# A change to a kernel

A Trainium2 kernel in raw Bass. Each change is traced through the code before it is run; then its result is given, and at the end why.

## The inputs

From the reference program:

~~~python
kernel_name = 'mk_seq_postln_d2_jaxref_r8_1ad02a'
~~~

The reference program's inputs, by name, type and shape:

~~~text
L0_attn_x: float32 [4, 512, 256]
L0_attn_Wq: float32 [256, 256]
L0_attn_Wk: float32 [256, 256]
L0_attn_Wv: float32 [256, 256]
L0_attn_Wo: float32 [256, 256]
L0_attn_Wb: float32 [256, 16]
L0_ffn_amp_w: float32 [256, 256]
L0_ffn_amp_b: float32 [256]
L0_ffn_ph_w: float32 [256, 256]
L0_ffn_ph_b: float32 [256]
L0_ffn_ent_w: float32 [2, 256, 1024]
L0_ffn_ent_b: float32 [2, 1024]
L0_ffn_ent_pw: float32 [2, 1024, 256]
L0_ffn_ent_pb: float32 [2, 256]
L0_ffn_path_w: float32 [2, 2, 256, 256]
L0_ffn_path_b: float32 [2, 2, 256]
L0_ffn_phase: float32 [2, 2, 256]
L0_ffn_ln3_g: float32 [2, 256]
L0_ffn_ln3_b: float32 [2, 256]
L0_ffn_ln4_g: float32 [2, 256]
L0_ffn_ln4_b: float32 [2, 256]
L1_attn_c_attn_w: float32 [288, 256]
L1_attn_c_attn_b: float32 [288]
L1_attn_c_proj_w: float32 [256, 256]
L1_attn_c_proj_b: float32 [256]
L1_ffn_Wg: float32 [256, 8]
L1_ffn_W: float32 [8, 256, 256]
L1_ffn_b: float32 [8, 256]
~~~

## The kernel

This version passes the check below. Parts that the changes do not touch are left out, as marked.

~~~python
import itertools
from contextlib import ExitStack
import numpy as np
import concourse.bass as bass
from concourse import mybir
ALU = mybir.AluOpType
ACT = mybir.ActivationFunctionType
AX = mybir.AxisListType
F32 = mybir.dt.float32
BF16 = mybir.dt.bfloat16
I32 = mybir.dt.int32
P = 128
B, N, D, H = 4, 512, 256, 16
HD = D // H
# ... lines 15 to 18 left out
NG = NT // G4
HG = H // 4
CH = 16
# ... lines 22 to 32 left out
    def sem(name):
        held.append(nc.alloc_semaphore(prefix + name))
        return held[-1]
    return sem
def bcast(ap, dims):
    return bass.AP(tensor=ap.tensor, offset=ap.offset, ap=[list(ap.ap[0])] + [list(d) for d in dims])
def rows_bcast(dram, offset, n):
    return bass.AP(tensor=dram.tensor, offset=dram.offset + offset, ap=[[0, P], [1, n]])
def idle_products(nc, g, bank, n):
    for _ in range(n):
        nc.tensor.matmul(g.ps[:, bank, 3 * P:4 * P], g.idf[:, :], g.idf[:, :], start=True, stop=True)
def idle_row_products(nc, g, bank0, col, n=1):
    for _ in range(n):
        for j in range(4):
            r = slice(SLOT * j, SLOT * j + SLOT)
            nc.tensor.matmul(g.ps[:, bank0 + j, col:col + P], g.idf[r, :], g.idf[r, :], start=True, stop=True)
def idle_column_products(nc, g, bank, col, n=1):
    for _ in range(n):
        for j in range(4):
            r = slice(SLOT * j, SLOT * j + SLOT)
            nc.tensor.matmul(g.ps[r, bank, col:col + P], g.idf[:, r], g.idf[:, :], start=True, stop=True)
def heads_stored(eng, g, i):
    eng.wait_ge(g.q_st[i], 16 * NG // 2)
    eng.wait_ge(g.k_st[i], 16 * 4 * NG // 2)
def phase_qkv(nc, g):
    with ExitStack() as ctx:
        sb = lambda n, s, d=F32: ctx.enter_context(nc.sbuf_tensor(n, s, d))
        sem = semaphores(nc, ctx, "")
        WC = 3 * D + H
# ... lines 62 to 64 left out
        g.beta = sb("beta", [P, NT, H])
        AT = [g.kt_or_probs[:, HG * NT * P:], w_xT[:, 0:4 * 2 * D], g.rows32k[:, 0:4 * 2 * D], g.rows32k[:, 4 * 2 * D:8 * 2 * D]]
# ... lines 67 to 69 left out
        qp = sb("q_slot_rows", [P, G4, H, 32])
        QKT = [g.rows32k[:, 8 * 2 * D:].rearrange("p (x b i) -> p x b i", x=8, b=B), sb("q_kb_T", [P, 8, B, P])]
        cosT, sinT = sb("rope_cos", [P, NT, HD]), sb("rope_sin", [P, NT, HD])
        ss = sb("k_sumsq", [P, G4, H])
# ... lines 74 to 85 left out
        def store_heads(eng, q, x, r0, n):
            eng.dma_start(g.heads_d[x, r0:r0 + n].rearrange("p (x b n) -> p (x b) n", x=HG, b=B)[:, :, q * P:(q + 1) * P],
                          QKT[q % 2][r0:r0 + n, 4 * x:4 * x + 4, :, :].rearrange("p x b n -> p (x b) n")).then_inc((g.q_st, g.k_st)[x][q % 2], 16)
        def gram_rows(copy, q, j):
            return copy(AT[q].rearrange("p (f k j m) -> p j k f m", f=2, k=G4 * HG, j=4)[:, j, :, :, :], ps[:, j, :].rearrange("p (k f m) -> p k f m", f=2, m=CH))
        def store_gram(eng, q):
            dst = bass.AP(tensor=g.gram_d.tensor, offset=g.gram_d.offset + q * G4 * D, ap=[[2 * NT * D, P], [NT * D, 2], [1, G4 * D]])
            eng.dma_start(dst, AT[q].rearrange("p (f n) -> p f n", f=2)).then_inc(g.gram_st[q], 16)
        @block.sync
        def _(sp):
# ... lines 96 to 98 left out
            sp.dma_start(g.idf[:, :], g.ident_d).then_inc(ld_i, 16)
# ... lines 100 to 105 left out
            for q in range(NG):
                if q == LAST:
# ... lines 108 to 113 left out
                    for b in range(B):
                        for hf in range(2):
                            src = bass.AP(tensor=g.beta_d.tensor, offset=(R * b + CH * hf) * NT * H, ap=[[H, NT], [NT * H, CH], [1, H]])
                            p0 = 2 * NT * b + hf
                            sp.dma_start(g.bl[p0:p0 + 2 * NT - 1:2, :, :], src).then_inc(g.bl_ok, 16)
# ... lines 119 to 124 left out
        def _(act):
# ... lines 126 to 145 left out
            def exp(q):
                be = g.beta[:, q * G4:(q + 1) * G4, :]
                act.wait_ge(v_sb, (q + 1) * G4)
                nc.scalar.activation(be, be, ACT.Exp, scale=-1.0).then_inc(bexp, 1)
# ... lines 150 to 189 left out
        def sines(engine, q, h):
            qv, t2v = rope_views(q)
            for lo, hi in ((0, 8), (8, 0)):
                sv = bcast(sinT[:, q * G4:(q + 1) * G4, lo:lo + 8], [[HD, G4], [0, H], [1, 8]])
                engine.tensor_tensor(t2v[:, :, h:h + H, lo:lo + 8], qv[:, :, h:h + H, hi:hi + 8], sv, ALU.mult).then_inc(sin_ok, 1)
        def key_rows(eng, engine, q):
            gs = slice(q * G4, (q + 1) * G4)
            eng.wait_ge(rs_ok, 2 * q + 2)
            eng.wait_ge(rot_ok, 2 * q + 1)
            kv = qk[:, q % 2 * G4:q % 2 * G4 + G4, D:].rearrange("p c (h e) -> p c h e", e=HD)
            engine.tensor_tensor(g.KBP[:, gs, :, 0:HD], kv, bcast(ss[:, :, :], [[H, G4], [1, H], [0, HD]]), ALU.mult).then_inc(kn_ok, 1)
            eng.wait_ge(kn_ok, q + 1)
            eng.wait_ge(beta_ok, 2 * q + 2)
            engine.tensor_tensor(g.KBP[:, gs, :, HD:2 * HD], g.KBP[:, gs, :, 0:HD], bcast(g.beta[:, gs, :], [[H, G4], [1, H], [0, HD]]), ALU.mult).then_inc(kb_ok, 1)
        @block.vector
        def _(dve):
# ... lines 206 to 208 left out
            def evac(c):
                dve.wait_ge(v_ps, c + 1)
                nc.vector.tensor_copy(g.VK[:, c, :, 0:HD], ps[:, 4 + c % 2, 0:D].rearrange("p (h e) -> p h e", h=H))
                nc.vector.tensor_copy(g.beta[:, c, :], ps[:, 4 + c % 2, D:D + H]).then_inc(v_sb, 1)
# ... lines 213 to 218 left out
            def cosines_and_sums(q):
# ... lines 220 to 224 left out
                cv = bcast(cosT[:, q * G4:(q + 1) * G4, :], [[HD, G4], [0, 2 * H], [1, HD]])
# ... lines 226 to 230 left out
                if q == LAST:
                    dve.wait_ge(ss_ok, q + 1)
                    sines(nc.vector, q, H)
# ... lines 234 to 274 left out
        def _(pool):
            pool.wait_ge(ld_c, 32)
            for q in range(NG):
# ... lines 278 to 283 left out
                if q < LAST:
                    pool.wait_ge(ss_ok, q + 1)
                    sines(nc.gpsimd, q, H)
                    key_rows(pool, nc.gpsimd, q)
        @block.tensor
        def _(pe):
            pe.wait_ge(ld_i, 16)
            def xpose(c):
                if c % G4 == 0:
                    pe.wait_ge(ld_x[c // G4], 16 * B)
                if c >= 2:
                    pe.wait_ge(xT_sb, c - 1)
                for k in range(KD):
                    last = nc.tensor.transpose(ps[:, c % 2, k * P:(k + 1) * P], g.X[:, c, k * P:(k + 1) * P], g.idf[:, :])
                last.then_inc(xT_ps, 1)
            def project(c):
                pe.wait_ge(xT_sb, c + 1)
                if c == 0:
                    pe.wait_ge(ld_w, 64)
                if c >= 2:
                    pe.wait_ge(qk_sb, c - 1)
                    pe.wait_ge(v_sb, c - 1)
                for k in range(KD):
                    last = nc.tensor.matmul(ps[:, 2 + c % 2, :], xT[:, c % G4, k, :], w[:, k, 0:2 * D], start=(k == 0), stop=(k == KD - 1))
                last.then_inc(qk_ps, 1)
                for k in range(KD):
                    last = nc.tensor.matmul(ps[:, 4 + c % 2, 0:D + H], xT[:, c % G4, k, :], w[:, k, 2 * D:], start=(k == 0), stop=(k == KD - 1))
                last.then_inc(v_ps, 1)
            def q_heads(c):
                pe.wait_ge(rot_ok, 2 * (c // G4 + 1))
                if c >= 1:
                    pe.wait_ge(qt_sb, c)
                for x in range(HG):
                    last = nc.tensor.transpose(ps[:, 7, x * P:(x + 1) * P], qp[:, c % G4, 4 * x:4 * x + 4, :].rearrange("p h e -> p (h e)"), g.idf[:, :])
                last.then_inc(qT_ps, 1)
            def k_heads(c):
                pe.wait_ge(kb_ok, c // G4 + 1)
                if c >= 1:
                    pe.wait_ge(kk_sb, 2 * c)
                for x in range(HG):
                    last = nc.tensor.transpose(ps[:, 6, x * P:(x + 1) * P], g.KBP[:, c, 4 * x:4 * x + 4, :].rearrange("p h e -> p (h e)"), g.idf[:, :])
                last.then_inc(kT_ps, 1)
            def gram(q):
                pe.wait_ge(kk_sb, 2 * G4 * (q + 1))
                if q == 0:
                    pe.wait_ge(xT_sb, NT)
                    pe.wait_ge(qk_sb, NT)
                else:
                    pe.wait_ge(at_ok[0], 4 * q)
                for c in range(G4):
                    for x in range(HG):
                        o = (HG * c + x) * R
                        for b in range(B):
                            for j in range(4):
                                kt = g.KT[SLOT * j:SLOT * j + HD, x, G4 * q + c, R * b:R * b + R]
                                last = nc.tensor.matmul(ps[R * b:R * b + R, j, o:o + R], kt, kt, start=True, stop=True)
                last.then_inc(gram_ps, 1)
            xpose(0)
            for c in range(NT + KLAG):
                if c + 1 < NT:
                    xpose(c + 1)
                if c < NT:
                    project(c)
                if c == NT + 3:
                    k_heads(c - KLAG)
                    gram(c - NT - 1)
                if QLAG <= c < NT + QLAG:
                    q_heads(c - QLAG)
                if KLAG <= c and c != NT + 3:
                    k_heads(c - KLAG)
                if c in (NT + 1, NT + 2):
                    gram(c - NT - 1)
            gram(LAST)
def phase_delta(nc, g, OT):
    ps = g.ps
    UW = g.KT
    NV, NB2 = 4, 2 * NT
    with ExitStack() as both:
        sb = lambda n, s, d=F32: both.enter_context(nc.sbuf_tensor(n, s, d))
        VA = g.VK[:, :, :, :].rearrange("p c h e -> p (c h e)")[:, 0:NV * 2 * N].rearrange("p (v f j q b e) -> p v f j q b e", v=NV, f=2, j=4, q=2, b=B)
        VC = sb("v_new_and_ones", [P, 2, H, 2 * HD])
        IS = sb("eye_and_state", [P, 2, 2, B, HD])
        eye, own = sb("slot_eye_and_minus_one", [P, HD + 1]), sb("own_columns", [P, 2, B * HD])
        delta_blocks(nc, g, ps, UW, VC, IS, eye, own)
        delta_scan(nc, g, ps, UW, VA, VC, IS, eye, own, NV, NB2, OT)
def delta_blocks(nc, g, ps, UW, VC, IS, eye, own):
# ... lines 370 to 388 stand in the diff
        def load_blocks(eng, b0):
            for c0, c1 in ((0, NT - G4), (NT - G4, NT)):
                for q in range(c0 // G4, c1 // G4):
                    eng.wait_ge(g.gram_st[q], 16)
                for b in (b0, b0 + 1):
                    for hf in range(2):
                        p0 = 2 * NT * b + hf
                        src = bass.AP(tensor=g.gram_d.tensor, offset=g.gram_d.offset + ((R * b + CH * hf) * 2 + hf) * NT * D + c0 * D, ap=[[D, c1 - c0], [2 * NT * D, CH], [1, D]])
                        eng.dma_start(L[p0 + 2 * c0:p0 + 2 * c1 - 1:2, :, :, :].rearrange("p j h i -> p j (h i)"), src).then_inc(l_ok, 16)
        def load_inverse(eng, n, hf):
            x, t = n // NT4, n % NT4
            eng.wait_ge(td_zero, BUF[n] + 1)
            if BEFORE[n] is not None:
                eng.wait_ge(uw_ps, 2 * BEFORE[n] + 2)
            eng.wait_ge(inv_st, 16 * (x + 1))
            for b in range(B):
                r0, p0 = R * b + CH * hf, 2 * NT * b + 8 * t + hf
                src = bass.AP(tensor=g.inv_d.tensor, offset=(x * P + p0) * CH * P, ap=[[P, CH], [2 * CH * P, 4], [1, P]])
                eng.dma_start(TD[BUF[n]][r0:r0 + CH, :, 2 * b + hf, :, :].rearrange("p c h i -> p c (h i)"), src).then_inc(td_ld[BUF[n]], 16)
        def uw_copied(pe, u):
            if u < NP:
                pe.wait_ge(uw_ok[1], u + 1)
            elif u % 2:
                pe.wait_ge(uw_ok[1], NP + (u - NP + 1) // 2)
            else:
                pe.wait_ge(uw_ok[0], (u - NP) // 2 + 1)
        @block.tensor
        def _(pe):
            for u in range(2 * NP):
                n, x = u // 2, u // NP
                if u % 2 == 0:
                    pe.wait_ge(td_ld[BUF[n]], 16 * 2 * B * ROUND[n])
                if u >= 4:
                    uw_copied(pe, u - 4)
                for cc in range(2):
                    for q in range(2):
                        for j in range(4):
                            last = nc.tensor.matmul(ps[SLOT * j:SLOT * j + SLOT, u % 4, (2 * cc + q) * P:(2 * cc + q + 1) * P],
                                                    g.VK[:, u % NP * 2 + cc, 4 * (2 * x + q) + j, :], TD[BUF[n]][:, u % 2 * 2 + cc, :, 4 * q + j, :], start=True, stop=True)
                last.then_inc(uw_ps, 1)
            idle_products(nc, g, 7, 12)
        @block.vector
        def _(dve):
# ... lines 432 to 455 stand in the diff
        @block.scalar
        def _(act):
# ... lines 458 to 463 stand in the diff
                act.wait_ge(uw_ps, u + 1)
                uw_rows(nc.scalar.copy, u).then_inc(uw_ok[1], 1)
                if u in (1, 3):
                    load_inverse(act, u // 2 + 2, 1)
            for n in (4, 5, 6):
                load_inverse(act, n, 1)
            for u in range(NP + 1, 2 * NP, 2):
                act.wait_ge(uw_ps, u + 1)
                uw_rows(nc.scalar.copy, u).then_inc(uw_ok[1], 1)
                if u == NP + 1:
                    load_inverse(act, 7, 1)
        @block.gpsimd
        def _(pool):
            for i in range(2):
                heads_stored(pool, g, i)
            nc.gpsimd.memset(T[:, :, :, :, :], 0.0).then_inc(t_init, 1)
            pool.wait_ge(t_init, 1)
# ... lines 481 to 494 stand in the diff
            for i in range(2):
                heads_stored(sp, g, i)
            load_blocks(sp, 0)
# ... lines 498 to 504 stand in the diff
            sp.wait_ge(ld, 32)
def delta_scan(nc, g, ps, UW, VA, VC, IS, eye, own, NV, NB2, OT):
    with ExitStack() as ctx:
        sem = semaphores(nc, ctx, "")
        mask_ld, ones_ok = sem("mask_loaded"), sem("ones_rows")
        g.maskq = g.forever.enter_context(nc.sbuf_tensor("mask_q_rows", [P, N], F32, side="right"))
        g.QS, g.KS = (g.ring.enter_context(nc.sbuf_tensor(n, [P, g.NS, HG, N], F32, side="right")) for n in ("q_heads", "kb_heads"))
        is_ok, vn_ps, vn_ok, su_ps = ([sem(f"{n}{f}") for f in range(2)] for n in ("eye_and_state", "v_new_psum", "v_new_rows", "state_psum"))
        vc_ok, vc_out = sem("v_new_chunk"), [sem(f"v_new_stored{i}") for i in range(2)]
        ctx.enter_context(g.ring)
        side = lambda n, s, d=F32: g.ring.enter_context(nc.sbuf_tensor(f"l0_{n}", s, d, side="right"))
        PT = g.kt_or_probs[:, :].rearrange("p (v j n) -> p v j n", v=2, j=4)
        att = Attention(nc, g, ctx, "l0", OT, lambda b, gq: g.QS[:, b % g.NS, gq, :], lambda b, gq: g.KS[:, b % g.NS, gq, :], True, 0,
                        lambda b, kb, h: g.VN[:, b, kb, 32 * h:32 * h + 32], PT, side)
        block = ctx.enter_context(nc.Block())
        WB = B * HD
        @block.tensor
        def _(pe):
            for s in range(NB2):
                c = s // 2
                for f in range(2):
                    if s:
                        pe.wait_ge(is_ok[f], s)
                    for q in range(2):
                        for j in range(4):
                            r = slice(SLOT * j, SLOT * j + SLOT)
                            last = nc.tensor.matmul(ps[:, 4 * f + j, WB * q:WB * (q + 1)], UW[r, 2 * f + q, c, :], IS[r, f, q, :, :].rearrange("p b e -> p (b e)"), start=True, stop=True)
                    last.then_inc(vn_ps[f], 1)
                if s + 1 < NB2:
                    for f in range(2):
                        if f == 1:
                            idle_column_products(nc, g, 1, 0, 2)
                        pe.wait_ge(vn_ok[f], s + 1)
                        for q in range(2):
                            for j in range(4):
                                last = nc.tensor.matmul(ps[SLOT * j:SLOT * j + SLOT, 4 * f, 2 * WB + WB * q:2 * WB + WB * (q + 1)], g.KBP[:, c, 4 * (2 * f + q) + j, :],
                                                        VA[:, s % NV, f, j, q, :, :].rearrange("p b e -> p (b e)"), start=True, stop=True)
                        last.then_inc(su_ps[f], 1)
            pe.wait_ge(vn_ok[1], NB2)
            def rows_stored():
                for i in range(2):
                    pe.wait_ge(vc_out[i], 16 * B * NT // 2)
            att.tensor(pe, rows_stored)
        @block.vector
        def _(dve):
            def state(s, f):
                dve.wait_ge(su_ps[f], s)
                if s > 1:
                    dve.wait_ge(is_ok[f], s - 1)
                st = IS[:, f, :, :, :].rearrange("p q b e -> p (q b e)")
                nc.vector.scalar_tensor_tensor(out=st, in0=ps[:, 4 * f, 2 * WB:4 * WB], scalar=eye[:, HD:HD + 1], in1=st, op0=ALU.mult, op1=ALU.add).then_inc(is_ok[f], 1)
            for s in range(NB2):
                for f in range(2):
                    if s:
                        state(s, f)
                for f in range(2):
                    dve.wait_ge(vn_ps[f], s + 1)
                    if s >= NV:
                        dve.wait_ge(vc_ok, B * ((s - NV) // 2 + 1))
                    nc.vector.tensor_tensor(VA[:, s % NV, f, :, :, :, :].rearrange("p j q b e -> p j q (b e)"), ps[:, 4 * f:4 * f + 4, 0:2 * WB].rearrange("p j (q n) -> p j q n", q=2),
                                            bcast(own[:, s % 2, :], [[0, 4], [0, 2], [1, WB]]), ALU.mult).then_inc(vn_ok[f], 1)
            dve.wait_ge(mask_ld, 16)
            att.vector(dve)
        @block.scalar
        def _(act):
            att.scalar(act)
        @block.gpsimd
        def _(pool):
            def chunk(c):
                for f in range(2):
                    pool.wait_ge(vn_ok[f], 2 * c + 2)
                if c >= 2:
                    pool.wait_ge(vc_out[c % 2], 16 * B * (c // 2))
                for b in range(B):
                    r = slice(R * b, R * b + R)
                    out = VC[r, c % 2, :, 0:HD].rearrange("p (f q j) e -> p f j q e", f=2, q=2)
                    for f in range(2):
                        v0, v1 = (VA[r, (2 * c + i) % NV, f, :, :, b, :] for i in range(2))
                        last = nc.gpsimd.tensor_tensor(out[:, f, :, :, :], v0, v1, ALU.add)
                        if f == 1:
# ... lines 585 to 644 left out
def load_heads(eng, g, b):
    eng.dma_start(g.QS[:, b % g.NS, :, :], g.heads_d[0].rearrange("p (x b n) -> p x b n", x=HG, b=B)[:, :, b, :]).then_inc(g.heads_ld[b], 16)
    for j in range(4):
        load_keys(eng, g, b, j)
def load_queries(eng, g, b, x):
    eng.dma_start(g.QS[:, b % g.NS, x, :], g.heads_d[0].rearrange("p (x b n) -> p x b n", x=HG, b=B)[:, x, b, :]).then_inc(g.heads_ld[b], 16)
def load_keys(eng, g, b, j):
    r = slice(SLOT * j + HD, SLOT * j + 2 * HD)
    eng.dma_start(g.KS[r, b % g.NS, :, :], g.heads_d[1, r].rearrange("p (x b n) -> p x b n", x=HG, b=B)[:, :, b, :]).then_inc(g.heads_ld[b], 16)
def phase_attention(nc, g, name, OT, QT, KT, streamed, max_row, va):
    with ExitStack() as ctx:
        sb = lambda n, s, d=F32: ctx.enter_context(nc.sbuf_tensor(f"{name}_{n}", s, d))
# ... lines 657 to 671 left out
class Attention:
    def __init__(self, nc, g, ctx, name, OT, QT, KT, streamed, max_row, va, PT, sb):
        sem = semaphores(nc, ctx, f"{name}_")
# ... lines 675 to 691 left out
    def tensor(self, pe, rows_stored=None):
# ... lines 693 to 719 left out
        def maxT(G):
            pe.wait_ge(self.row_ok, max(ROW_AT[G, UNITS, 0] - 3, ROW_AT[G, ROW_SEQ[-1], 1] + 1))
            for t in range(4):
                last = self.nc.tensor.transpose(self.g.ps[:, self.row_bank(G, UNITS, 0), t * P:(t + 1) * P], self.mx[:, G % 2, t, :], self.g.idf[:, :])
# ... lines 724 to 762 left out
    def vector(self, dve):
        dve.wait_ge(self.zero_ok, 1)
        for n, (G, u, i) in enumerate(ROW_AT):
            b, gq = G // HG, G % HG
            dve.wait_ge(self.row_ps, n + 1)
            if u < UNITS:
                c = SLOT * (2 * (u % 2) + i) + self.max_row
                for t, o in ROWS[u]:
                    w = (t + 1) * P
                    last = self.nc.vector.tensor_tensor_reduce(out=self.junk[:, n % 4, o:o + w], in0=self.g.ps[:, self.row_bank(G, u, i), o:o + w], in1=self.g.maskq[:, N - w:N], scale=-1.0,
# ... lines 773 to 778 left out
    def scalar(self, act):
        for n, (G, u, i) in enumerate(SCORE_AT):
            b, gq = G // HG, G % HG
            if u < UNITS:
# ... lines 783 to 786 left out
                self.nc.scalar.activation(self.PT[:, G % 2, 2 * (u % 2) + i, o:o + w], self.g.ps[:, self.e_bank(G, u, i), 0:w], ACT.Exp, scale=SCALE).then_inc(self.x_ok, 1)
# ... lines 788 to 800 left out
class LayerNorm:
    def __init__(self, nc, ctx, name, eps):
        self.nc = nc
        sb = lambda n, s: ctx.enter_context(nc.sbuf_tensor(f"{name}_{n}", s, F32))
        sem = semaphores(nc, ctx, f"{name}_")
# ... lines 806 to 830 left out
    def apply_act(self, act, n, out, x):
        s = n % 4
        act.wait_ge(self.nm_ok, n + 1)
        self.nc.scalar.activation(out, x, ACT.Identity, scale=self.rs[:, s, :], bias=self.nm[:, s, :]).then_inc(self.y_ok, 1)
    def apply(self, dve, n, out, x):
        s = n % 4
        dve.wait_ge(self.rs_ok, n + 1)
        self.nc.vector.tensor_scalar(out, x, self.mv[:, s, 0:1], self.rs[:, s, :], ALU.subtract, ALU.mult).then_inc(self.y_ok, 1)
def phase_out_proj(nc, g, OT):
    with ExitStack() as ctx:
        sb = lambda n, s, d=F32: ctx.enter_context(nc.sbuf_tensor(f"l1p_{n}", s, d))
        sem = semaphores(nc, ctx, "l1p_")
        ps = g.ps
        W, bias = g.cpT, g.cpb
        rec, on, onT = sb("inv_sum", [P, 2, H]), sb("heads", [P, 2, D]), sb("headsT", [P, 2, KD, P])
# ... lines 846 to 865 left out
        def _(pe):
            def rows(c):
                if c >= 2:
                    pe.wait_ge(on_ok, c - 1)
                for q in range(HG):
                    last = nc.tensor.transpose(ps[:, c % 2, q * P:(q + 1) * P], OT[:, q, c, :], g.idf[:, :])
                last.then_inc(o_ps, 1)
            def headsT(c):
# ... lines 874 to 876 left out
                for k in range(KD):
                    last = nc.tensor.transpose(ps[:, 2 + c % 2, k * P:(k + 1) * P], on[:, c % 2, k * P:(k + 1) * P], g.idf[:, :])
# ... lines 879 to 886 left out
            def xpose(c):
# ... lines 888 to 890 left out
                for k in range(KD):
                    last = nc.tensor.transpose(ps[:, 6, k * P:(k + 1) * P], g.XR[:, c, k * P:(k + 1) * P], g.idf[:, :])
# ... lines 893 to 915 left out
        def _(dve):
            def heads(c):
# ... lines 918 to 920 left out
                v = ps[:, c % 2, :].rearrange("p (h e) -> p h e", h=H)
                nc.vector.reciprocal(rec[:, c % 2, :], v[:, :, HD]).then_inc(rec_ok, 1)
                dve.wait_ge(rec_ok, c + 1)
                nc.vector.tensor_tensor(on[:, c % 2, :].rearrange("p (h e) -> p h e", h=H), v[:, :, 0:HD],
                                        bcast(rec[:, c % 2, :], [[1, H], [0, HD]]), ALU.mult).then_inc(on_ok, 1)
# ... lines 926 to 987 left out
STEPS = (["cols"] + [f"ewT0_{i}" for i in range(4)] + ["mod0", "mod1", "W0_0", "W0_1"] + [f"ewT1_{i}" for i in range(4)]
         + ["b0", "c0", "b1", "c1", "W2_0", "A1", "W2_1", "A2_0", "A2_1", "M2", "b2", "c2", "A3_0", "A3_1", "M3", "b3", "c3", "M4", "D4", "EK"])
STEP = {n: i for i, n in enumerate(STEPS)}
def phase_proj_weights(nc, g, OT):
    KF = 4 * D // P
    with ExitStack() as ctx:
        sb = lambda n, s, d=F32: ctx.enter_context(nc.sbuf_tensor(f"l0p_{n}", s, d))
        sem = semaphores(nc, ctx, "l0p_")
        ps = g.ps
        W = sb("wo", [P, KD, D])
        rec, on, onT = sb("inv_sum", [P, 2, H]), sb("heads", [P, 2, D]), sb("headsT", [P, 2, KD, P])
        ewT = g.rows32k[:, 0:2 * KF * D].rearrange("p (l k n) -> p l k n", l=2, k=KF)
# ... lines 1000 to 1016 left out
        def read(eng, *steps):
            for s in steps:
                eng.wait_ge(w_free[STEP[s] % 2], STEP[s] // 2 + 1)
# ... lines 1020 to 1029 left out
        def _(pe):
            def rows(c):
                if c >= 2:
                    pe.wait_ge(on_ok, c - 1)
                for q in range(HG):
                    last = nc.tensor.transpose(ps[:, c % 2, q * P:(q + 1) * P], OT[:, q, c, :], g.idf[:, :])
# ... lines 1036 to 1045 left out
            def tile(c):
# ... lines 1047 to 1051 left out
                for k in range(KD):
                    last = nc.tensor.transpose(ps[:, 2 + c % 2, k * P:(k + 1) * P], on[:, c % 2, k * P:(k + 1) * P], g.idf[:, :])
# ... lines 1054 to 1060 left out
            def columns():
                pe.wait_ge(g.early_ld, 16 * EARLY_LOADS)
                nc.tensor.transpose(bank("cols")[:, 0:NVEC], g.vec_rows[0:NVEC, :], g.idf[0:NVEC, 0:NVEC]).then_inc(w_ps, 1)
            def ent_wT(l, i):
                o = bank(f"ewT{l}_{i}")
                for k in range(2):
                    for m in range(KD):
                        last = nc.tensor.transpose(o[:, k * D + m * P:k * D + (m + 1) * P], ew[:, l, m, (2 * i + k) * P:(2 * i + k + 1) * P], g.idf[:, :])
                last.then_inc(w_ps, 1)
            def modulation(l):
                o = bank(f"mod{l}")
                pe.wait_ge(mod_st, 10)
                for i in range(4):
                    last = nc.tensor.matmul(o[:, i * P:(i + 1) * P], bcast(mc[:, 0, 4 * l + i:4 * l + i + 1], [[0, P]]), g.idf[:, :], start=True, stop=True)
                last.then_inc(w_ps, 1)
            def ent_product(l, m):
# ... lines 1077 to 1081 left out
                nc.tensor.matmul(o[:, m * P:(m + 1) * P], g.idf[:, :], g.idf[:, :], start=False, stop=True).then_inc(w_ps, 1)
# ... lines 1083 to 1110 left out
            def first_T():
                o = bank("A1")
                pe.wait_ge(fold_st, 1)
                for m in range(KD):
                    for k in range(KD):
                        last = nc.tensor.transpose(o[:, m * D + k * P:m * D + (k + 1) * P], g.M[:, k, m * P:(m + 1) * P], g.idf[:, :])
# ... lines 1117 to 1132 left out
            def bias_rows():
# ... lines 1134 to 1139 left out
                for k in range(KD):
                    last = nc.tensor.matmul(o[:, k * P:(k + 1) * P], DS[:, 1, k, :], g.idf[:, :], start=False, stop=(k == KD - 1))
                last.then_inc(w_ps, 1)
            def inner_products():
# ... lines 1144 to 1151 left out
                for t in range(3):
                    for s in range(t + 1, 4):
                        for k in range(KD):
                            last = nc.tensor.matmul(o[:, c:c + s], bcast(A[s - 1][:, k, D + t:D + t + 1], [[0, P]]), A[s - 1][:, k, D:D + s], start=(k == 0), stop=(k == KD - 1))
# ... lines 1156 to 1209 left out
        def _(dve):
            def heads(c):
# ... lines 1212 to 1214 left out
                hv = ps[:, c % 2, :].rearrange("p (h e) -> p h e", h=H)
                nc.vector.reciprocal(rec[:, c % 2, :], hv[:, :, HD]).then_inc(rec_ok, 1)
                dve.wait_ge(rec_ok, c + 1)
                nc.vector.tensor_tensor(on[:, c % 2, :].rearrange("p (h e) -> p h e", h=H), hv[:, :, 0:HD], bcast(rec[:, c % 2, :], [[1, H], [0, HD]]), ALU.mult).then_inc(on_ok, 1)
# ... lines 1219 to 1264 left out
            def path_weights(l):
                o = ready(f"mod{l}")
                dve.wait_ge(g.path_ld, 16 * 4)
                nc.vector.tensor_tensor(pw[:, l, 0, :, :], pw[:, l, 0, :, :], bcast(o[:, 0:D], [[0, KD], [1, D]]), ALU.mult).then_inc(path_st, 1)
                nc.vector.tensor_tensor(pw[:, l, 1, :, :], pw[:, l, 1, :, :], bcast(o[:, D:], [[0, KD], [1, D]]), ALU.mult).then_inc(free(f"mod{l}"), 1)
# ... lines 1270 to 1273 left out
                for k in range(KD):
                    wd = Wf[:, 2 * l + 1, k, k * P:(k + 1) * P]
                    nc.vector.tensor_tensor(wd, wd, g.idf[:, :], ALU.add).then_inc(path_st, 1)
            def fold(s):
# ... lines 1278 to 1287 left out
                for k in range(KD):
                    if s:
                        gm = v("ln4_g", k) if s == 2 else v("ln3_g", 2 * (s // 2) + k)
                        last = nc.vector.tensor_scalar(Wf[:, s, k, :], Wf[:, s, k, :], wm[:, s, k:k + 1], gm, ALU.subtract, ALU.mult)
                    else:
                        last = nc.vector.tensor_scalar(g.M[:, k, 0:D], Wf[:, 0, k, :], wm[:, 0, k:k + 1], float(np.sqrt(2.0)), ALU.subtract, ALU.mult)
# ... lines 1294 to 1300 left out
            def centered(s):
# ... lines 1302 to 1304 left out
                else:
                    dve.wait_ge(const_ok, 1)
                    for k in range(KD):
                        last = nc.vector.tensor_copy(DS[:, 1, k, :].rearrange("p (j x) -> p j x", j=4)[:, :, 3], bcast(o[:, k:k + 1], [[0, 4]]))
                    last.then_inc(free("c3"), 1)
            def slots():
                read(dve, "A3_0", "A3_1", "c2")
                dve.wait_ge(const_ok, 1)
                for k in range(KD):
                    last = nc.vector.tensor_copy(DS[:, 0, k, :].rearrange("p (j x) -> p j x", j=4)[:, :, 0:3], bcast(A[2][:, k, D:D + 3], [[0, 4], [1, 3]]))
# ... lines 1315 to 1433 left out
        def _(pool):
# ... lines 1435 to 1437 left out
            nc.gpsimd.tensor_tensor(cen[:, 0, :], cen[:, 0, :], g.idf[:, :], ALU.add).then_inc(const_ok, 1)
# ... lines 1439 to 1456 left out
def phase_ffn(nc, g):
    with ExitStack() as ctx:
        sb = lambda n, s, d=F32: ctx.enter_context(nc.sbuf_tensor(f"ffn_{n}", s, d))
        sem = semaphores(nc, ctx, f"ffn_")
        ps = g.ps
        Z = g.rows32k[:, :].rearrange("p (c n) -> p c n", c=NT)
# ... lines 1463 to 1483 left out
        def _(pe):
            def xpose(kind, c):
# ... lines 1486 to 1488 left out
                if kind == "s":
                    pe.wait_ge(sr_ok, 3 * (c + 1))
                    pe.wait_ge(c_ok, 3)
                    last = nc.tensor.transpose(ps[:, n % 2, 0:P], S[:, 4 * c:4 * c + 4, :].rearrange("p j e -> p (j e)"), g.idf[:, :])
                else:
# ... lines 1494 to 1496 left out
                    for k in range(KD):
                        last = nc.tensor.transpose(ps[:, n % 2, k * P:(k + 1) * P], src[:, k * P:(k + 1) * P], g.idf[:, :])
# ... lines 1499 to 1551 left out
            def l1_weights(j):
# ... lines 1553 to 1557 left out
                for k in range(KD):
                    src = g.ca[0:r, j, k * P:(k + 1) * P] if j < 3 else g.cp[:, j - 3, k * P:(k + 1) * P]
                    last = nc.tensor.transpose(ps[:, n % 2, k * P:k * P + r], src, g.idf[0:r, 0:r])
                last.then_inc(t_ps, 1)
            def l1_x(c):
# ... lines 1563 to 1565 left out
                for k in range(KD):
                    last = nc.tensor.transpose(ps[:, n % 2, k * P:(k + 1) * P], g.X[:, c, k * P:(k + 1) * P], g.idf[:, :])
# ... lines 1568 to 1573 left out
        def _(act):
# ... lines 1575 to 1609 left out
            def sine(q):
# ... lines 1611 to 1613 left out
                nc.scalar.activation(Z[:, gs, D:], Z[:, gs, D:], ACT.Sin, scale=-PI, bias=pih[:, 0:1]).then_inc(sn_ok, 1)
            def squares(c):
                b = 4 + 2 * (c % 2)
                act.wait_ge(m_ps, c + 1)
                for s, src in enumerate((ps[:, b, 0:D], ps[:, b, D:2 * D], ps[:, b + 1, 0:D])):
# ... lines 1619 to 1622 left out
                    nc.scalar.activation(junk[:, s, :], src, ACT.Square, scale=1.0 / 16, accum_out=nrm[:, c, s:s + 1]).then_inc(sq_ok, 1)
# ... lines 1624 to 1626 left out
            def last_std(c):
                act.wait_ge(y_ps, c + 1)
                nc.scalar.activation(junk[:, 3, :], ps[:, y_bank(c), 0:D], ACT.Square, scale=1.0 / 16, accum_out=nrm[:, c, 3:4]).then_inc(y_sq, 1)
# ... lines 1630 to 1804 left out
def phase_l1_qkv(nc, g):
    with ExitStack() as ctx:
        sem = semaphores(nc, ctx, f"l1q_")
# ... lines 1808 to 1812 left out
        def _(pe):
            def values(b):
# ... lines 1815 to 1817 left out
                for t in range(4):
                    last = nc.tensor.transpose(ps[:, 6 + b % 2, t * P:(t + 1) * P], g.KT1[:, b, t * P:(t + 1) * P], g.idf[:, :])
# ... lines 1820 to 1847 left out
def phase_moe(nc, g):
    with ExitStack() as ctx:
        sb = lambda n, s, d=F32: ctx.enter_context(nc.sbuf_tensor(f"moe_{n}", s, d))
        sem = semaphores(nc, ctx, f"moe_")
        ps = g.ps
        We, be, XR, rt = g.We, g.be, g.XR, g.route
        lim, below, tile_no, row_no, before = (rt[:, ROUTE[i]:ROUTE[i + 1]] for i in range(5))
# ... lines 1855 to 1884 left out
        def _(pe):
# ... lines 1886 to 1895 left out
            for q in range(NG):
                for j in range(G4):
                    last = nc.tensor.transpose(ps[0:E, 2 + q, j * P:(j + 1) * P], cb[:, q * G4 + j, :], g.idf[:, :])
# ... lines 1899 to 1906 left out
            for i in range(NFILL):
                nc.tensor.matmul(ps[:, 6 + i % 2, :], g.idf[:, :], We[:, i % 2, 0:2, :].rearrange("p e n -> p (e n)"), start=True, stop=True)
            pe.wait_ge(expert_ok, 1)
            def sortedT(t):
# ... lines 1911 to 1915 left out
                for k in range(KD):
                    last = nc.tensor.transpose(ps[:, 2 + t % 2, k * P:(k + 1) * P], xs[:, t, k * P:(k + 1) * P], g.idf[:, :])
# ... lines 1918 to 1976 left out
        def _(dve):
            per_tile = lambda t: bcast(t[:, :], [[1, NT], [0, E]])
# ... lines 1979 to 1986 left out
            step(nc.vector.tensor_tensor(lg[:, :, :], lg[:, :, :], per_tile(mxl), ALU.subtract))
            dve.wait_ge(or_ok, E)
            step(nc.vector.scalar_tensor_tensor(out=oh[:, :, :], in0=lg[:, :, :], scalar=0.0, in1=bcast(order[:, :], [[0, NT], [1, E]]), op0=ALU.is_equal, op1=ALU.mult))
# ... lines 1990 to 2001 left out
            step(nc.vector.tensor_tensor(cb[:, :, :], oh[:, :, :], bcast(XR[:, 0, 2 * D:2 * D + 1], [[XW, NT], [0, E]]), ALU.mult))
            dve.wait_ge(cnt_ps, 1)
            dve.wait_ge(g.route_ld, 16)
            step(nc.vector.tensor_tensor(cm[:, :, :], bcast(ps[:, 1, 0:E], [[1, E], [0, NT]]), bcast(lim, [[0, E], [1, NT]]), ALU.is_gt))
            step(nc.vector.tensor_reduce(tl[:, :], cm[:, :, :], AX.X, ALU.add))
            step(nc.vector.tensor_tensor(tm[:, :, :], bcast(tl[:, :], [[0, E], [1, E]]), below.rearrange("p (e x) -> p e x", e=E), ALU.mult))
            step(nc.vector.tensor_reduce(st[:, :], tm[:, :, :], AX.X, ALU.add))
            dve.wait_ge(pre_ps, 1)
            step(nc.vector.scalar_tensor_tensor(out=pf[:, :, :], in0=bcast(st[:, :], [[0, NT], [1, E]]), scalar=float(P), in1=ps[:, 0, 0:NT * E].rearrange("p (c e) -> p c e", c=NT),
# ... lines 2011 to 2018 left out
            step(nc.vector.tensor_tensor(te[:, :, :], bcast(tile_no, [[1, NTS], [0, E]]), bcast(en[:, :], [[0, NTS], [1, E]]), ALU.is_ge))
# ... lines 2020 to 2037 left out
def program(nc, g, upto=99):
    with ExitStack() as ctx:
        sb = lambda n, s, d=F32: ctx.enter_context(nc.sbuf_tensor(n, s, d))
# ... lines 2041 to 2043 left out
        g.idf = sb("identity", [P, P])
# ... lines 2045 to 2051 left out
        rows32k = g.rows32k = sb("rows_32k", [P, NT * 2 * D])
        g.QKR = rows32k[:, :].rearrange("p (c n) -> p c n", c=NT)
        g.VN = rows32k[:, :].rearrange("p (b k n) -> p b k n", b=B, k=4)
# ... lines 2055 to 2057 left out
        part = lambda i: g.rows32k[:, late[i]:late[i + 1]]
# ... lines 2059 to 2062 left out
        with ExitStack() as c2:
            sb2 = lambda n, s, d=F32: c2.enter_context(nc.sbuf_tensor(n, s, d))
            g.vk_or_heads, g.kb_or_ent = sb2("v_and_k_rows_or_heads", [P, NT * H * 2 * HD]), sb2("kb_slot_rows_or_ent", [P, NT * H * SLOT])
            g.VK = g.vk_or_heads[:, :].rearrange("p (c h e) -> p c h e", c=NT, h=H)
            g.KBP = g.kb_or_ent[:, :].rearrange("p (c h e) -> p c h e", c=NT, h=H)
# ... lines 2068 to 2071 left out
            g.gram_st, g.bl_ok = [ctx.enter_context(nc.semaphore(f"gram_stored{q}")) for q in range(NG)], ctx.enter_context(nc.semaphore("block_beta_loaded"))
            with ExitStack() as c3:
                g.kt_or_probs = c3.enter_context(nc.sbuf_tensor("kT_or_probs", [P, 2 * 4 * PTW], F32))
                g.KT = g.kt_or_probs[:, 0:HG * NT * P].rearrange("p (g c m) -> p g c m", g=HG, c=NT)
                g.bl = c3.enter_context(nc.sbuf_tensor("block_beta", [P, CH, H], F32))
# ... lines 2077 to 2097 left out
        g.xTm = g.rows32k[:, 0:NT * KD * P].rearrange("p (c k m) -> p c k m", c=NT, k=KD)
# ... lines 2099 to 2111 left out
def consts():
# ... lines 2113 to 2120 left out
    return {
        "ident": np.eye(P, dtype=np.float32),
        "maskq": np.concatenate([np.zeros((P, N - P), np.float32), np.where(k > q, low, np.float32(0))], 1),
        "chain": np.concatenate([np.where(slot == col, 1, 0), np.where(slot >= HD, -1, 0),
                                 np.where((q // R == own // HD % B) & (q % R // CH == own // (B * HD)), 1, 0)], 1).astype(np.float32),
# ... lines 2126 to 2135 left out
def build(nc, arrays, upto=99):
# ... lines 2137 to 2144 left out
    g.gram_d, g.inv_d = scratch("gram_scratch", (2, P, 2, NT * P), F32), scratch("inverse_scratch", (2, P, CH * P), F32)
    g.beta_d = scratch("beta_scratch", (P, NT * H), F32)
    g.sorted_d = scratch("sorted_scratch", (NTS * P, XW), F32)
    program(nc, g, upto)
def kernel(**inputs):
# ... lines 2150 to 2153 left out
    arrays.update(consts())
# ... lines 2155 to 2157 left out
~~~

## The check

Each version is built for the chip and then run in the instruction-level simulator with its race detector on. The run must end, and the outputs must be finite and agree with the reference within bounds. A version can fail by a data race, a semaphore race, a deadlock, NaN or inf, wrong values, a read of memory that it has not written, or a refusal by the build. The simulator fills memory that was never written with NaN and refuses most reads of bytes that still belong to an earlier tile.

## Change 1, to the kernel above

~~~diff
--- before.py
+++ after.py
@@ -370,19 +370,36 @@
     with ExitStack() as ctx:
         sb = lambda n, s, d=F32: ctx.enter_context(nc.sbuf_tensor(n, s, d))
         sem = semaphores(nc, ctx, "")
-        H2 = H // 2
+        H2, HV = H // 2, 6
         L, bl = sb("block_A", [P, CH, H, CH]), g.bl
         T = sb("block_inv", [P, 2, CH, H2, CH])
-        tmp = sb("update", [P, 64 * H2])
+        tmp, tmp2 = sb("update", [P, 64 * HV]), sb("update_pool", [P, 64 * (H2 - HV)])
         NP, NT4, STEPS = NT // 2, NT // 4, 2 * (CH - 1)
         TD = [t.rearrange("p (c x h i) -> p c x h i", c=4, x=2 * B, h=H2) for t in (g.rows32k[:, 0:4 * P * H2], g.rows32k[:, 4 * P * H2:8 * P * H2],
                                                                                    L[:, :, :, :].rearrange("p j h i -> p (j h i)"))]
         BUF, BEFORE, ROUND = (0, 1, 0, 1, 0, 1, 2, 0), (None, None, 0, 1, 2, 3, None, 4), (1, 1, 2, 2, 3, 3, 1, 4)
-        l_ok, la_ok, t_init, t_step = sem("block_A_loaded"), sem("block_A_scaled"), sem("inv_init"), sem("inv_step")
+        l_ok, la_ok, t_init, t_step = sem("block_A_loaded"), [sem(f"block_A_scaled{i}") for i in range(2)], sem("inv_init"), [sem(f"inv_step{i}") for i in range(2)]
         uw_ok, inv_st = [sem(f"uw_rows{i}") for i in range(2)], sem("inv_stored")
         ld, start_ok = sem("chain_consts_loaded"), sem("chain_start")
         td_zero, td_ld, uw_ps = sem("inv_diagonals_zeroed"), [sem(f"inv_diagonal_loaded{i}") for i in range(3)], sem("uw_psum")
         block = ctx.enter_context(nc.Block())
+        def scale_A(engine, x, h0, h1, done):
+            for j in range(0, CH, 4):
+                lj = L[:, j:j + 4, H2 * x + h0:H2 * x + h1, j + 1:]
+                engine.tensor_tensor(lj, lj, bcast(bl[:, j:j + 4, H2 * x + h0:H2 * x + h1], [[H, 4], [1, h1 - h0], [0, CH - 1 - j]]), ALU.mult).then_inc(done, 1)
+        def substitute(eng, engine, x, h0, h1, room, done):
+            nh = h1 - h0
+            for j in range(CH - 1):
+                n_m, n_i = j + 1, CH - 1 - j
+                t = bcast(room[:, :], [[nh * n_i, n_m], [n_i, nh], [1, n_i]])
+                a = bcast(L[:, j, H2 * x + h0:H2 * x + h1, j + 1:], [[0, n_m], [CH, nh], [1, n_i]])
+                tj = bcast(T[:, x, 0:1, h0:h1, j:j + 1], [[H2 * CH, n_m], [CH, nh], [0, n_i]])
+                ti = T[:, x, 0:n_m, h0:h1, j + 1:]
+                if j or x:
+                    eng.wait_ge(done, STEPS * x + 2 * j)
+                engine.tensor_tensor(t, a, tj, ALU.mult).then_inc(done, 1)
+                eng.wait_ge(done, STEPS * x + 2 * j + 1)
+                engine.tensor_tensor(ti, ti, t, ALU.subtract).then_inc(done, 1)
         def uw_rows(copy, u):
             x, c = u // NP, u % NP * 2
             return copy(UW[:, 2 * x:2 * x + 2, c:c + 2, :], ps[:, u % 4, :].rearrange("p (c q m) -> p q c m", c=2, q=2))
@@ -432,24 +449,11 @@
             dve.wait_ge(g.bl_ok, 16 * 2 * B)
             dve.wait_ge(l_ok, 16 * 4 * B)
             for x in range(2):
-                for j in range(0, CH, 4):
-                    lj = L[:, j:j + 4, H2 * x:H2 * x + H2, j + 1:]
-                    nc.vector.tensor_tensor(lj, lj, bcast(bl[:, j:j + 4, H2 * x:H2 * x + H2], [[H, 4], [1, H2], [0, CH - 1 - j]]), ALU.mult).then_inc(la_ok, 1)
+                scale_A(nc.vector, x, 0, HV, la_ok[0])
                 if x == 0:
                     dve.wait_ge(t_init, CH + 1)
-                for j in range(CH - 1):
-                    n_m, n_i = j + 1, CH - 1 - j
-                    t = bcast(tmp[:, :], [[H2 * n_i, n_m], [n_i, H2], [1, n_i]])
-                    a = bcast(L[:, j, H2 * x:H2 * x + H2, j + 1:], [[0, n_m], [CH, H2], [1, n_i]])
-                    tj = bcast(T[:, x, 0:1, :, j:j + 1], [[H2 * CH, n_m], [CH, H2], [0, n_i]])
-                    ti = T[:, x, 0:n_m, :, j + 1:]
-                    if j == 0:
-                        dve.wait_ge(la_ok, CH // 4 * (x + 1))
-                    if j or x:
-                        dve.wait_ge(t_step, STEPS * x + 2 * j)
-                    nc.vector.tensor_tensor(t, a, tj, ALU.mult).then_inc(t_step, 1)
-                    dve.wait_ge(t_step, STEPS * x + 2 * j + 1)
-                    nc.vector.tensor_tensor(ti, ti, t, ALU.subtract).then_inc(t_step, 1)
+                dve.wait_ge(la_ok[0], CH // 4 * (x + 1))
+                substitute(dve, nc.vector, x, 0, HV, tmp, t_step[0])
             for u in range(NP, 2 * NP, 2):
                 dve.wait_ge(uw_ps, u + 1)
                 uw_rows(nc.vector.tensor_copy, u).then_inc(uw_ok[0], 1)
@@ -458,6 +462,8 @@
             for i in range(2):
                 heads_stored(act, g, i)
             load_blocks(act, 2)
+            for x in range(2):
+                nc.scalar.activation(g.rows32k[:, 4 * P * H2 * x:4 * P * H2 * (x + 1)], bcast(g.idf[:, :], [[0, 4 * H2], [1, P]]), ACT.Copy, scale=0.0).then_inc(td_zero, 1)
             load_inverse(act, 0, 1)
             load_inverse(act, 1, 1)
             for u in range(NP):
@@ -481,14 +487,19 @@
             for m in range(CH):
                 nc.gpsimd.memset(T[:, :, m, :, m], 1.0).then_inc(t_init, 1)
             nc.gpsimd.memset(VC[:, :, :, :], 1.0).then_inc(start_ok, 1)
-            for q in (2, 3):
-                pool.wait_ge(g.gram_st[q], 16)
-            for x in range(2):
-                nc.gpsimd.memset(g.rows32k[:, 4 * P * H2 * x:4 * P * H2 * (x + 1)], 0.0).then_inc(td_zero, 1)
             pool.wait_ge(ld, 32)
             for f in range(2):
                 nc.gpsimd.tensor_copy(IS[:, f, :, :, :].rearrange("p q b e -> p (q b) e"), bcast(eye[:, :], [[0, 2 * B], [1, HD]])).then_inc(start_ok, 1)
-            pool.wait_ge(t_step, 2 * STEPS)
+            pool.wait_ge(t_init, CH + 1)
+            pool.wait_ge(start_ok, 3)
+            pool.wait_ge(g.bl_ok, 16 * 2 * B)
+            pool.wait_ge(l_ok, 16 * 4 * B)
+            for x in range(2):
+                scale_A(nc.gpsimd, x, HV, H2, la_ok[1])
+                pool.wait_ge(la_ok[1], CH // 4 * (x + 1))
+                substitute(pool, nc.gpsimd, x, HV, H2, tmp2, t_step[1])
+            for i in range(2):
+                pool.wait_ge(t_step[i], 2 * STEPS)
             nc.gpsimd.memset(L[:, :, :, :], 0.0).then_inc(td_zero, 1)
         @block.sync
         def _(sp):
@@ -498,7 +509,8 @@
             sp.dma_start(eye[:, :], g.chain_d[:, 0:HD + 1]).then_inc(ld, 16)
             sp.dma_start(own[:, :, :].rearrange("p i n -> p (i n)"), g.chain_d[:, HD + 1:]).then_inc(ld, 16)
             for x in range(2):
-                sp.wait_ge(t_step, STEPS * (x + 1))
+                for i in range(2):
+                    sp.wait_ge(t_step[i], STEPS * (x + 1))
                 sp.dma_start(g.inv_d[x], T[:, x, :, :, :].rearrange("p m h i -> p (m h i)")).then_inc(inv_st, 16)
                 for n in range(NT4 * x, NT4 * x + NT4):
                     load_inverse(sp, n, 0)
~~~

### Trace

1. The hunks, in order.
 - Setup: `HV = 6`. `tmp` becomes `tmp` (64·6) plus `tmp2` (64·2). `la_ok` and `t_step` become two-entry lists. Helpers `scale_A` and `substitute` are added.
 - Vector: handles heads 0 to 5 of each half with `tmp`, `la_ok[0]` and `t_step[0]`.
 - Scalar: two Copy activations with scale 0.0 write rows32k 0:4096 and 4096:8192, each incrementing `td_zero`.
 - GpSimd: loses the `gram_st` waits and the two rows32k memsets. It gains heads 6 and 7 with `tmp2`, `la_ok[1]` and `t_step[1]`, ahead of the L memset, which increments `td_zero`.
 - Sync: waits on both `t_step` entries before storing T.

2. Sizes. H = 16, H2 = 8, CH = 16, P = 128 and NT = B·N/P = 16. `tmp` plus `tmp2` is 384 + 128 = 512 floats, the old total. The largest product is n_m·n_i = 8·8 = 64 at j = 7, so 64·nh fits both rooms exactly. No growth.

3. Do the two halves of the substitution overlap? In `scale_A`, `L[:, j:j + 4, H2 * x + h0:H2 * x + h1, j + 1:]` touches heads 8x to 8x+5 on Vector and 8x+6 to 8x+7 on GpSimd. T uses `h0:h1` likewise: 0:6 against 6:8. The `bcast` calls keep the sliced offset, so `a` and `tj` start at h0. The strides H2·CH for m and CH for h are those of T. Disjoint bytes, matching shapes.

4. Step counts, with STEPS = 30. For x = 0, j = 0 there is no wait on `done`, but `la_ok` ≥ 4 and `t_init` ≥ 17 were awaited. The multiply makes 1, the wait asks 1, the subtract makes 2. For j = 7 the wait is 14, then 15. For j = 14 it is 28, then 29, ending at 30. For x = 1, j = 0 the wait is 30, so the old room and T are settled. The last value is 60. Each list entry has a single incrementing engine, so every value means one exact instruction.

5. GpSimd prerequisites. `t_init` gets 1 + 16 = 17, and the wait is CH + 1 = 17. `start_ok` gets VC 1 plus IS 2, and the wait is 3. `bl_ok` is 16·8 = 128. `l_ok` counts, for each of sync and scalar, 2 column ranges × 2 batches × 2 halves = 8 DMAs, so 16 DMAs and 256 = 16·4·4. Blocks and betas are therefore loaded before GpSimd reads them. Its operands are all SBUF, which the engine may access, and it waits through `done` between dependent steps. `tmp2` is first written by the multiply, then read.

6. Store of T. Sync waits for 30 on both entries before `inv_d[0]`, and 60 on both before `inv_d[1]`. The x = 1 writes go to `T[:, 1]`, not to what the first store reads. This closes.

7. Is rows32k free when Scalar zeroes it? AT[2] and AT[3] lie in 0:4096 and `QKT[0]` in 4096:8192. Scalar ran `heads_stored` for both i, and `load_blocks(act, 2)` waits `g.gram_st[q]` for q = 0, 1, 2 and then 3. All earlier stores out of those bytes have finished. Dropping the GpSimd `gram_st` waits loses nothing there, because the order now comes from Scalar.

8. The activation itself. The output is [P, 4096]; the input is idf repeated, [P, 32, 128], also 4096 elements. 0.0 times an identity is a finite zero. The free size is under the 64K that the Trainium skill (ScalarE: Activation LUTs) gives for SBUF. Whether the builder wants equal dimension lists as well as equal counts is not shown in the printed lines, so it is not counted as a fault.

9. Deadlock? Scalar zeroes before it waits on `inv_st`. Up to the end of the substitution, Vector and GpSimd need only loads, inits, their own steps and, on GpSimd, `heads_stored`. Sync needs `t_step`, then `td_zero`. BUF 2 is used by n = 6, which needs `td_zero` ≥ 3; the L memset follows `t_step` 60 on both engines, and neither engine waits for PE before that. No cycle.

10. `td_zero`, now with increments from two engines. Scalar gives A1 (first half of rows32k) and A2 (second half). GpSimd gives G (L). The waits are `eng.wait_ge(td_zero, BUF[n] + 1)`: 1 for buffer 0, 2 for buffer 1, 3 for buffer 2. Previously all three came from GpSimd in one queue, so 1, 2 and 3 named particular memsets. Is G still ordered behind A1 and A2?

11. Everything that gates G: `ld`, `t_init`, `start_ok`, `bl_ok`, `l_ok`, and `t_step[0]` and `t_step[1]` at 60. The only tie to Scalar is `l_ok`, raised by DMAs that Scalar issues in `load_blocks`, before its activations. Vector's chain to `t_step[0]` = 60 waits on `bl_ok`, `l_ok`, `t_init`, `la_ok[0]` and itself. None of these comes after A1 or A2. The Trainium skill (the big picture page) says engines run in parallel and synchronize only through semaphores. So G is unordered with A1 and A2.

12. Follow sync. After `t_step` 30 it issues the store, then `load_inverse(sp, 0, 0)` waits `td_zero` ≥ 1. That wait can be met by A1, or by G if Scalar were late. For n = 1, ≥ 2 can be met by A1 + A2 or by A1 + G. Is G held back until sync's wait has passed? G depends on no sync action after `l_ok` and `ld`: `inv_st` and `td_ld` do not feed Vector's or GpSimd's substitution. So G is ordered neither before nor after the wait. If it stood in for A2, inverse blocks would land in a buffer that is zeroed afterwards.

13. Does a later wait repair this? `inv_st` ≥ 16 in the same function follows only from the T store, not from A1 or A2. Scalar's own wait for n = 0 is served by A1 ahead of it, but sync has no such help. By likely timing, two activations of 4096 columns, about 3.6 µs each by the Trainium skill's ScalarE formula, finish long before 60 substitution steps. The values would normally be right; the ambiguity is in the ordering.

14. Remaining places. `uw_ok` and `td_ld` are unchanged. The L memset waits for both `t_step` entries, so no reader of L is still active on either engine.

15. Weighing. Data split, counts and space close. The one fault met is `td_zero`: increments from Scalar and GpSimd that nothing orders, with exact-value waits on sync that either can satisfy. A race detector that works from ordering rather than observed time should report a semaphore race. The possible data overwrite in rows32k follows from the same cause and ranks behind it. The forecast is a semaphore race.

Verdict before the run: it fails with a semaphore race (chance of passing: 25 in 100).

### Result

The version failed with a semaphore race.

~~~text
SemaphoreRace: Pool (I-2626) increments semaphore 133:inv_diagonals_zeroed from 2 to 3 and is not ordered after Activation (I-2387)'s wait for it >= 1, which can be met by Activation (I-2384) (incremented it to 1) and also by this update: on hardware the wait may pass after either.
~~~

## Trying a fix

Steps 10 to 12 found this: Pool I-2626 is the L memset, raising `td_zero` (semaphore 133) from 2 to 3; Activation I-2384 is the first zeroing. The message names Scalar's wait I-2387, which step 13 exempted. The memset must follow both Scalar increments.

~~~diff
--- before.py
+++ after.py
@@ -501,4 +501,5 @@
             for i in range(2):
                 pool.wait_ge(t_step[i], 2 * STEPS)
+            pool.wait_ge(td_zero, 2)
             nc.gpsimd.memset(L[:, :, :, :], 0.0).then_inc(td_zero, 1)
         @block.sync
~~~

With `pool.wait_ge(td_zero, 2)` ahead of it, the L memset follows both activations, so the counts 1, 2 and 3 again name buffers 0, 1 and 2 for Scalar and sync alike. Scalar's zeroing waits on nothing from GpSimd in this block, so no cycle arises, and no space or semaphore is added. The remaining risk is a second fault in the split substitution or in the zeroing that the first report hid; the trace's counts make that less likely. Chance of passing: 86 in 100.

The patched version passed the check.

The run confirms that ordering the L memset behind both activations removes the report and that no second fault shows; the patched version was not run on a chip. The patch cures the fault and gives up only a possible overlap of that memset with Scalar's zeroing. "The memset must follow both Scalar increments" is too strong: the memset could instead increment a semaphore of its own, on which `load_inverse` waits for buffer 2.

## Why change 1 failed

For a wait for at least a count, an increment that the wait did not count is safe when it is ordered after the wait, or after the increments that the wait counted. The L memset was ordered after neither. In the kernel before the change all three increments came from GpSimd's one queue, the two rows32k memsets first.

On a chip, harm would need the memset to finish before a Copy does, so that inverse blocks land in rows32k and are then zeroed. The code does not forbid that, but about 60 substitution steps per engine stand before the memset; whether it happens is not run.

The trace in hindsight. The forecast was right, and steps 10 to 12 decided it: "So G is unordered with A1 and A2."

Step 13 is false in "Scalar's own wait for n = 0 is served by A1 ahead of it, but sync has no such help": the reported wait is Scalar's own, and the message says the Pool update can meet it too. Step 15 again names only the waits on sync, and its "exact-value waits" is wrong: `wait_ge` waits for at least a count. Step 11's "Everything that gates G" leaves out GpSimd's `heads_stored` and `la_ok[1]` waits, which do not order G after A1 or A2, so its conclusion stands.

The recounts in steps 2, 4 and 5 hold: 512 floats, 64 at j = 7, 60 steps, 17, 128 and 256. That both activations finish long before the substitution, in step 13, was not measured.

Step 8's operand doubt is settled for the build and simulator, since the patched version keeps those activations. The overwrite ranked second has the same cause and is gone there.

To carry over. When work that increments a shared semaphore moves to a second engine, check for every wait on it, those on the incrementing engine included, that each increment it is not meant to count is ordered after that wait or after the increments meant to meet it.
